# A change to a kernel

A Trainium2 kernel in raw Bass. Each change is traced through the code before it is run; then its result is given, and at the end why.

## The inputs

From the reference program:

~~~python
kernel_name = 'mk_sandwich_d2_jaxref_r4_0d4db4'
~~~

The reference program's inputs, by name, type and shape:

~~~text
L0_attn_x: float32 [2, 2048, 256]
L0_attn_rms1_w: float32 [256]
L0_attn_rms2_w: float32 [256]
L0_attn_W_in: float32 [1024, 256]
L0_attn_conv_w: float32 [512, 1, 4]
L0_attn_conv_b: float32 [512]
L0_attn_W_xproj: float32 [96, 512]
L0_attn_W_dt: float32 [512, 64]
L0_attn_b_dt: float32 [512]
L0_attn_A_log: float32 [512, 16]
L0_attn_D_skip: float32 [512]
L0_attn_W_out: float32 [256, 512]
L0_attn_W_router: float32 [8, 256]
L0_attn_gate_w: float32 [8, 512, 256]
L0_attn_up_w: float32 [8, 512, 256]
L0_attn_down_w: float32 [8, 256, 512]
L0_ffn_W_r: float32 [256, 256]
L0_ffn_W_k: float32 [256, 256]
L0_ffn_W_v: float32 [256, 256]
L0_ffn_mu_r: float32 [256]
L0_ffn_mu_k: float32 [256]
L1_attn_w_qkv: float32 [768, 256]
L1_attn_b_qkv: float32 [768]
L1_attn_w_o: float32 [256, 256]
L1_attn_b_o: float32 [256]
L1_ffn_ln1_weight: float32 [256]
L1_ffn_ln1_bias: float32 [256]
L1_ffn_ln2_weight: float32 [256]
L1_ffn_ln2_bias: float32 [256]
L1_ffn_qkv_weight: float32 [384, 256]
L1_ffn_proj_weight: float32 [256, 256]
L1_ffn_router_weight: float32 [8, 256]
L1_ffn_moe_w1: float32 [8, 256, 512]
L1_ffn_moe_w2: float32 [8, 512, 256]
~~~

## The kernel

This version passes the check below. Parts that the changes do not touch are left out, as marked.

~~~python
import concourse.bass as bass
from concourse import mybir
from contextlib import ExitStack
fp32 = mybir.dt.float32
bf16 = mybir.dt.bfloat16
i32 = mybir.dt.int32
u32 = mybir.dt.uint32
ALU = mybir.AluOpType
ACT = mybir.ActivationFunctionType
AX = mybir.AxisListType
P = 128
D = 256
DC = D // P
B, L = 2, 2048
TILES = B * L // P
BT = L // P
ED = 512
EC = ED // P
NS = 16
R = 64
KC = 4
T = 512
# ... lines 23 to 26 left out
FC = FF // P
# ... lines 28 to 36 left out
    def __init__(self, eng, sem, base=0, pad=None):
        self.eng, self.sem, self.n, self.base, self.pad = eng, sem, 0, base, pad
# ... lines 39 to 50 left out
    def sb(self, name, shape, dt=fp32):
        return self.ctx.enter_context(self.nc.sbuf_tensor(f"{self.tag}_{name}", shape, dt))
    def ps(self, name, shape, dt=fp32):
        return self.ctx.enter_context(self.nc.psum_tensor(f"{self.tag}_{name}", shape, dt))
    def sem(self, name):
        s = self.nc.alloc_semaphore(name=f"{self.tag}_{name}")
        self.sems.append(s)
        return s
# ... lines 59 to 96 left out
def mamba_phase(nc, io, per):
    H, LG, R2, ident = per.H, per.LG, per.R2, per.ident
    NBUF = 4
    with ExitStack() as ctx:
        m = Mem(nc, ctx, "a", per.sems)
        w_z = m.sb("w_z", [P, DC, ED])
        w_x = m.sb("w_x", [P, KC, DC, ED])
        w_proj = m.sb("w_proj", [P, EC, R + 2 * NS])
        w_dt = m.sb("w_dt", [R, ED])
        w_out = m.sb("w_out", [P, EC, D])
# ... lines 107 to 112 stand in the diff
        a_neg = m.sb("a_neg", [P, EC, NS])
        diag_d = m.sb("diag_d", [P, EC, P])
        halfneg = m.sb("halfneg", [P, TJ, 2])
        mv = m.sb("mv", [P, TJ, 2])
        st = m.sb("st", [P, TJ, 6])
        pad = m.sb("pad", [P, 8])
        pv = m.sb("pv", [P, TJ, 2])
        neg = m.sb("neg", [P, TJ])
# ... lines 121 to 129 left out
        hT = m.sb("hT", [P, DC, KC - 1 + T])
        halo = [m.sb(f"halo{s}", [P, DC, KC - 1]) for s in range(2)]
        xc = [m.sb(f"xc{s}", [P, EC, T]) for s in range(2)]
        z = [m.sb(f"z{s}", [P, EC, T]) for s in range(2)]
        delta = [m.sb(f"delta{s}", [P, EC, T]) for s in range(2)]
        u = [m.sb(f"u{s}", [P, EC, T]) for s in range(2)]
        b_bc = m.sb("b_bc", [P, NBUF, T])
        c_tok = [m.sb(f"c_tok{s}", [P, TJ, NS]) for s in range(2)]
        hs = [m.sb(f"hs{k}", [P, EC, T]) for k in range(NBUF)]
        carry = m.sb("carry", [P, 2, EC, NS])
        acc = [m.sb(f"acc{s}", [P, TJ, ED]) for s in range(2)]
        part = m.sb("part", [P, 2, TJ // 2, ED])
        w_m = hs[0][:, 0:DC, :]
# ... lines 143 to 145 left out
        fx = m.ps("fx", [P, T])
        fy = m.ps("fy", [P, T])
        s_w = m.sem("weights")
        s_wm = m.sem("conv_weights")
        s_wx = m.sem("tap_weights")
# ... lines 151 to 163 left out
        s_hn = m.sem("hn")
        s_xn = m.sem("layer_norm")
        s_halo = m.sem("halo")
        s_full = {"X": m.sem("x_task_full"), "Y": m.sem("y_task_full")}
        s_free = {"X": m.sem("x_task_free"), "Y": m.sem("y_task_free")}
        s_zc = m.sem("z_silu")
        s_xc = m.sem("xc")
# ... lines 171 to 176 stand in the diff
        s_ln = m.sem("ln")
        s_delta = m.sem("delta")
        s_u = m.sem("u")
        s_da = m.sem("dA")
        s_dbx = m.sem("dBx")
        s_scan = m.sem("scan")
        s_turn = m.sem("h_transposed")
# ... lines 184 to 195 left out
        EARLY = {2: ["f1"], 3: ["xc0.1"], 4: ["xc0.3"], 5: ["xc1.0"], 6: ["xc1.3"], 7: ["xc2.2"], 8: ["xc3.1"],
                 10: ["dt.2", "dt.3"], 11: ["d2", "d3"], 13: ["z0"], 14: ["z3"], 15: ["r"]}
        LATE = {1: ["y0", "f0"], 2: ["y1", "xc0.0"], 3: ["y2", "xc0.2"], 4: ["y3"], 5: ["xc1.1", "xc1.2"], 6: ["xc2.0", "xc2.1"],
                7: ["xc2.3", "xc3.0"], 8: ["xc3.2", "xc3.3"], 9: ["dt.0", "dt.1"], 10: ["d0", "d1"], 11: ["ct"], 12: ["o1"], 13: ["z1", "z2"],
                14: ["g0", "g1"]}
        BETWEEN = {12: ["o0"]}
        MID_ACT = {1: ["norms"], 2: ["f1"], 10: ["dt"], 11: ["d2", "d3"], 13: ["z0"], 14: ["x1", "z2", "z3"]}
        END_ACT = {0: ["moments"], 1: ["f0"], 4: ["xc0"], 5: ["own"], 6: ["xc1"], 7: ["xc2"], 8: ["silus"], 10: ["d0", "d1"],
                   11: ["exp", "round", "ct"], 12: ["ln"], 13: ["z1"], 14: ["g0", "g1"], 15: ["rows"]}
        LEAD, SHORT = 2, ()
# ... lines 206 to 212 stand in the diff
            return [t.split(".")[0] for t in names if side(t) == b and ("." not in t or t.endswith(".0"))]
        SEQ = {b: [t for n in range(NS) for t in first_parts(EARLY.get(n, []) + BETWEEN.get(n, []) + LATE.get(n, []), b)] for b in "XY"}
        FSEQ = {b: [t for t in FRONT if side(t) == b] for b in "XY"}
        OFF = (1, 3)
        ON = tuple(j for j in range(TJ) if j not in OFF)
        ND, NO, ADDS = len(ON), len(OFF), NS - 1
        def count(name, U):
            b = side(name)
            if U is None:
                return FSEQ[b].index(name) + 1
            return lin(U, len(SEQ[b]), len(FSEQ[b]) + SEQ[b].index(name) + 1)
        def h2T_of(s):
            return acc[s][:, 0:DC, :]
        def loaded(U, n):
            return lin(U, 16 * (NS // NBUF), 16 * (n // NBUF + 1))
        def turned(U, n, j):
            return lin(U, NS * TJ, TJ * n + j + 1 + TURNED)
        def summed_count(U, n, j):
            return lin(U, NS * ND, ND * n + ON.index(j) + 1 + ND)
        def part_count(U, n, j):
            return lin(U, NS * NO, NO * n + OFF.index(j) + 1 + NO)
# ... lines 234 to 240 stand in the diff
        def unit(i, hf):
            return (2, hf, i)
        def after(U):
            return (U[0], U[1] + 1, U[2])
        def before(U):
            return (U[0], U[1] - 1, U[2])
        block = ctx.enter_context(nc.Block())
        @block.sync
        def _(sp):
            xv = io["L0_attn_x"].rearrange("b (j p) d -> p (b j) d", p=P)
# ... lines 251 to 257 stand in the diff
            for t0, t1 in ((BT, BT + TJ), (TJ, BT), (BT + TJ, TILES)):
                sp.dma_start(H[:, t0:t1, :], xv[:, t0:t1, :]).then_inc(s_xr, 16)
            rv = io["norm_rows"].rearrange("(t p) d -> p t d", p=P)
            sp.sem_inc(s_rst, 16)
            def store_b(s, q):
                rows = slice(q * NS // 2, (q + 1) * NS // 2)
                sp.dma_start(io["b_rows"][s, rows, :], dbc[R + q * NS // 2:R + (q + 1) * NS // 2, :]).then_inc(s_bst, 16)
            def load_b(n, s):
                sp.dma_start(b_bc[:, n % NBUF, :], io["b_rows"][s, n:n + 1, :].broadcast_to([P, T])).then_inc(s_bl[n % NBUF], 16)
            sp.wait_ge(s_free["Y"], FSEQ["Y"].index("dt") + 1)
# ... lines 268 to 272 left out
            with sp.Fori(0, NB) as i:
                for hf in range(2):
                    U = unit(i, hf)
                    F = after(U)
                    for n in range(NS):
                        if n == NS - NBUF:
                            sp.wait_ge(s_free["Y"], count("dt", U))
                            store_b(1 - hf, 0)
                        sp.wait_ge(s_dbx, lin(U, 2 * NS, 2 * n + 2))
# ... lines 282 to 289 left out
            for k in range(NBUF):
                sp.wait_ge(s_bl[k], 16 * (2 * NB * (NS // NBUF) + 1))
# ... lines 292 to 295 left out
        def _(pool):
# ... lines 297 to 299 left out
            pool.memset(acc[1][:], 0.0).then_inc(s_const, 1)
            pool.memset(xc[1][:], 0.0).then_inc(s_prep, 1)
            pool.memset(part[:], 0.0).then_inc(s_const, 1)
            pool.wait_ge(s_const, 4)
            pool.sem_inc(s_prep, 1)
            def front_power(F, s):
# ... lines 306 to 308 left out
                pool.tensor_tensor(nb[s][:], pw[s][:], neg[:].unsqueeze(2).broadcast_to([P, TJ, 2]), ALU.mult).then_inc(s_pw, 1)
            def front_u(F, s, q):
                half = slice(2 * q, 2 * q + 2)
                pool.wait_ge(s_delta, lin(F, 2, q + 1))
                pool.tensor_tensor(u[s][:, half, :], delta[s][:, half, :], xc[s][:, half, :], ALU.mult).then_inc(s_u, 1)
# ... lines 314 to 322 left out
            def product(U, n, q, s):
                k, width = n % NBUF, 1 if n in SHORT else 2
                for c in range(2 * q, 2 * q + 2, width):
                    w = slice(c, c + width)
                    last = pool.tensor_tensor(hs[k][:, w, :], u[s][:, w, :], b_bc[:, k:k + 1, :].broadcast_to([P, width, T]), ALU.mult)
                last.then_inc(s_dbx, 1)
            def add(U, n, s):
                if n == 1:
                    return
                pool.wait_ge(s_part, part_count(U, n, OFF[-1]))
                pool.wait_ge(s_add, added_count(U, n, 1))
                pool.sem_inc(s_go, 1)
                pool.dma_start(acc[s][:, OFF[0]:TJ:2, :], part[:, n % 2], accum_op=ALU.add).then_inc(s_add, 16)
            F0 = (0, 0, None)
            front_power(F0, 0)
            for k in range(2):
# ... lines 339 to 350 stand in the diff
                    product(F0, n, q, 0)
            with pool.Fori(0, NB) as i:
                for hf in range(2):
                    U = unit(i, hf)
                    F = after(U)
                    tile0 = i * TJ + (BT - TJ if hf == 0 else 0)
                    for n in range(NS):
                        ahead = n + LEAD
                        if ahead == NS:
                            pool.wait_ge(s_u, lin(F, 2, 2))
                        pool.wait_ge(s_turn, lin(U, NS * TJ, TJ * (ahead - 2) + TURNED))
                        pool.wait_ge(s_carry, lin(U, NS, ahead - 2 + KEPT))
                        pool.wait_ge(s_bl[ahead % NBUF], loaded(U, ahead))
                        if n == 13:
                            pool.wait_ge(s_sub, lin(F, 2, 2))
# ... lines 366 to 375 left out
                        if n == 13:
                            pool.wait_ge(s_xc, lin(F, 1, 1))
                            pool.wait_ge(s_free[side("xc3")], count("xc3", U))
# ... lines 379 to 387 left out
        def _(act):
            link = Link(act, s_a)
            def moments(F):
# ... lines 391 to 393 left out
                act.activation(pv[:, :, 1], mv[:, :, 1], ACT.Copy, scale=1.0 + EPS_RMS, bias=EPS_LN * EPS_RMS).then_inc(s_pv, 1)
# ... lines 395 to 404 left out
            def evac(name, U, F, s, silu=False):
                b = side(name)
                ps = fx if b == "X" else fy
                done = s_free[b]
                act.wait_ge(s_full[b], count(name, U))
                k = int(name[-1]) if name[-1].isdigit() else 0
                if name in ("f0", "f1"):
                    act.activation(hT[:, k, KC - 1:], ps[:], ACT.Copy, scale=rms1[:, k:k + 1]).then_inc(done, 1)
                    if name == "f1":
                        act.wait_ge(s_free[side("f0")], count("f0", U))
                        act.wait_ge(s_free[side("f1")], count("f1", U))
                        act.activation(hT[:, :, 0:KC - 1], halo[s][:], ACT.Copy).then_inc(s_halo, 1)
                        act.wait_ge(s_halo, lin(F, 2, 1))
                        act.activation(halo[s][:], hT[:, :, T:], ACT.Copy).then_inc(s_halo, 1)
                elif name[:2] == "xc":
                    if silu:
                        act.activation(xc[s][:, k, :], ps[:], ACT.Silu, bias=conv_b[:, k:k + 1]).then_inc(done, 1)
                    else:
                        act.activation(xc[s][:, k, :], ps[:], ACT.Copy).then_inc(done, 1)
                elif name[0] == "z":
                    act.activation(z[s][:, k, :], ps[:], ACT.Copy).then_inc(done, 1)
                elif name == "dt":
                    if U is not None:
                        act.wait_ge(s_bst, lin(U, 32, 32))
                    act.activation(dbc[:], ps[0:R + 2 * NS, :], ACT.Copy).then_inc(done, 1)
                elif name[0] == "d":
                    act.activation(u[s][:, k, :], ps[:], ACT.Abs, bias=b_dt[:, k:k + 1]).then_inc(s_sp, 1)
                    act.activation(delta[s][:, k, :], ps[:], ACT.Relu, bias=b_dt[:, k:k + 1]).then_inc(done, 1)
                elif name == "ct":
                    act.activation(c_tok[s][:], ps[:, 0:TJ * ROWS].rearrange("p (a n) -> p a n", n=ROWS)[:, :, R + NS:],
                                   ACT.Copy).then_inc(done, 1)
                elif name in ("g0", "g1"):
                    act.activation(h2T_of(s)[:, k, :], ps[:], ACT.Copy, scale=per.rms2[:, k:k + 1]).then_inc(done, 1)
            def copy_x1(tile0):
                for j in range(TJ):
                    last = act.activation(x1[:, j, :], H[:, bass.ds(tile0 + j, 1), :].rearrange("p a d -> p (a d)"), ACT.Copy)
                last.then_inc(s_h1, 1)
            def norm_rows(tile0):
                for j in range(TJ):
                    last = act.activation(x1[:, j, :], H[:, bass.ds(tile0 + j, 1), :].rearrange("p a d -> p (a d)"), ACT.Copy,
                                          scale=R2[:, bass.ds(tile0 + j, 1)])
                last.then_inc(s_rows, 1)
            def gates(U, s):
                for name in ("z2", "z3"):
                    act.wait_ge(s_free[side(name)], count(name, before(U)))
                act.activation(z[s][:], z[s][:], ACT.Silu).then_inc(s_zc, 1)
            def silus(U, F, s):
                for c in range(EC - 1):
                    act.wait_ge(s_free[side(f"xc{c}")], count(f"xc{c}", U))
# ... lines 454 to 459 stand in the diff
            def softplus_round(F, s):
                act.wait_ge(s_sp, lin(F, EC + 1, EC + 1))
                act.activation(acc[s][:].rearrange("p a b -> p (a b)"), u[s][:].rearrange("p a b -> p (a b)"), ACT.Copy,
                               bias=1.0).then_inc(s_q, 1)
            def softplus_ln(F, s):
                act.wait_ge(s_fix, lin(F, 2, 2))
                act.activation(u[s][:], u[s][:], ACT.Ln, bias=1.0).then_inc(s_ln, 1)
            def factor(U, n, c, s):
                k = n % NS
                act.wait_ge(s_scan, lin(U, NS * EC, (n - 1) * EC + c + 1 + SCANNED))
                act.activation(dA[c][:], delta[s][:, c, :], ACT.Exp, scale=a_neg[:, c, k:k + 1]).then_inc(s_da, 1)
            def weighted(U, n, j, s):
# ... lines 472 to 475 left out
                if n == 1:
                    act.wait_ge(s_free[side("ct")], count("ct", before(U)))
# ... lines 478 to 482 left out
                act.activation(to, hT_ps[j % 2][:], ACT.Copy, scale=c_tok[s][:, j, k:k + 1]).then_inc(s_part, 1)
            F0 = (0, 0, None)
            moments(F0)
            act.wait_ge(s_pw, 1)
            norms(0, 0)
            act.wait_ge(s_w, N_WEIGHTS)
            act.wait_ge(s_prep, N_PREP - 1 - EC)
            act.sem_inc(s_zc, 1)
            act.sem_inc(s_part, NO)
            for name in FRONT:
                if name == "xc0":
                    link(act.activation(a_neg[:], a_log[:], ACT.Exp))
# ... lines 495 to 512 stand in the diff
            with act.Fori(0, NB) as i:
                for hf in range(2):
                    U = unit(i, hf)
                    F = after(U)
                    tile0 = i * TJ + (BT - TJ if hf == 0 else 0)
                    def task(name):
                        if name == "exp":
                            softplus_exp(F, 1 - hf)
                        elif name == "round":
                            softplus_round(F, 1 - hf)
                        elif name == "ln":
                            softplus_ln(F, 1 - hf)
                        elif name == "x1":
                            copy_x1(tile0)
                        elif name == "moments":
# ... lines 528 to 540 left out
                    for n in range(NS):
                        here = hf if n else 1 - hf
                        there = hf if n + 1 < NS else 1 - hf
                        if n == NS - 1:
                            act.wait_ge(s_delta, lin(F, 2, 2))
# ... lines 546 to 550 left out
                        if n == 14:
                            for o in ("o0", "o1"):
                                act.wait_ge(s_free[side(o)], count(o, U))
                        act.activation(carry[:, here, :, (n - 1) % NS], hs[(n - 1) % NBUF][:, :, T - 1],
                                       ACT.Copy).then_inc(s_carry, 1)
# ... lines 556 to 573 left out
            act.wait_ge(s_free["Y"], len(FSEQ["Y"]) + 2 * NB * len(SEQ["Y"]) + 2)
            act.wait_ge(s_rst, 16 * (2 * NB + 1))
            copy_x1(TILES - TJ)
            for name in ("g0", "g1"):
                k = int(name[-1])
                act.wait_ge(s_full["Y"], len(FSEQ["Y"]) + 2 * NB * len(SEQ["Y"]) + 3 + k)
                act.activation(h2T_of(1)[:, k, :], fy[:], ACT.Copy, scale=per.rms2[:, k:k + 1]).then_inc(s_free["Y"], 1)
# ... lines 581 to 583 left out
        def _(dve):
            dve.memset(hs[NBUF - 1][:], 0.0).then_inc(s_prep, 1)
# ... lines 586 to 593 left out
            def flat(t, q):
                return t[:].rearrange("p a b -> p (a b)")[:, q * 2 * T:(q + 1) * 2 * T]
            def softplus_fix(F, s):
                dve.wait_ge(s_q, lin(F, 1, 1))
                for q in range(2):
                    dve.scalar_tensor_tensor(out=flat(acc[s], q), in0=flat(acc[s], q), scalar=-1.0, in1=flat(u[s], q),
                                             op0=ALU.add, op1=ALU.subtract).then_inc(s_fix, 1)
            def softplus_sub(F, s):
                for q in range(2):
                    dve.wait_ge(s_fix, lin(F, 2, q + 1))
                    dve.tensor_tensor(flat(delta[s], q), flat(delta[s], q), flat(acc[s], q), ALU.subtract).then_inc(s_sub, 1)
            def softplus_add(F, s):
                dve.wait_ge(s_ln, lin(F, 1, 1))
                for q in range(2):
                    dve.wait_ge(s_sub, lin(F, 2, q + 1))
                    dve.tensor_tensor(flat(delta[s], q), flat(delta[s], q), flat(u[s], q), ALU.add).then_inc(s_delta, 1)
            def gated(U, c, s):
                b = side(f"y{c}")
                dve.wait_ge(s_full[b], count(f"y{c}", U))
                if c == 0:
                    dve.wait_ge(s_zc, lin(U, 1, 1))
                dve.tensor_tensor(z[s][:, c, :], (fx if b == "X" else fy)[:], z[s][:, c, :], ALU.mult).then_inc(s_free[b], 1)
# ... lines 616 to 631 left out
            def summed(U, n, j, s):
# ... lines 633 to 637 left out
                if k == 0:
                    if j == 0:
                        dve.wait_ge(s_free[side("ct")], count("ct", before(U)))
                    dve.tensor_scalar(acc[s][:, j, :], hT_ps[j % 2][:], weight, None, ALU.mult).then_inc(s_acc, 1)
                    return
                dve.wait_ge(s_acc, lin(U, NS * ND, ND * (n - 1) + ON.index(j) + 1 + ND))
                dve.scalar_tensor_tensor(out=acc[s][:, j, :], in0=hT_ps[j % 2][:], scalar=weight,
                                         in1=acc[s][:, j, :], op0=ALU.mult, op1=ALU.add).then_inc(s_acc, 1)
            F0 = (0, 0, None)
            dve.wait_ge(s_x, 16)
            stats(0)
            dve.wait_ge(s_wm, 32)
            for k in range(KC):
                last = dve.tensor_tensor(w_x[:, k, :, :], w_m, taps[:, k:k + 1, :].broadcast_to([P, DC, ED]), ALU.mult)
            last.then_inc(s_wx, 1)
            dve.memset(c_tok[1][:], 0.0).then_inc(s_prep, 1)
            for s in range(2):
                dve.memset(halo[s][:], 0.0).then_inc(s_prep, 1)
# ... lines 656 to 664 stand in the diff
            pre = link.n
            with dve.Fori(0, NB) as i:
                link = Link(dve, s_d, i * PER_D + pre, pad)
                for hf in range(2):
                    U = unit(i, hf)
                    F = after(U)
                    tile0 = i * TJ + (BT - TJ if hf == 0 else 0)
                    for n in range(NS):
                        k = n % NBUF
                        here = hf if n else 1 - hf
                        def scan(c):
                            if c % 2 == 0:
                                dve.wait_ge(s_dbx, lin(U, 2 * NS, 2 * n + c // 2 + 1))
                            dve.wait_ge(s_da, lin(U, NS * EC, n * EC + c + 1))
                            dve.tensor_tensor_scan(hs[k][:, c, :], dA[c][:], hs[k][:, c, :],
# ... lines 680 to 689 left out
                        if n == 13:
                            dve.wait_ge(s_full["X"], count("o1", U))
                            residual(1, fx, tile0).then_inc(s_free["X"], 1)
                        if n == 14:
                            dve.wait_ge(s_free["X"], count("o1", U))
# ... lines 695 to 701 left out
                        if n == 12:
                            softplus_fix(F, 1 - hf)
                            softplus_sub(F, 1 - hf)
                            dve.wait_ge(s_full["Y"], count("o0", U))
                            dve.wait_ge(s_xn, lin(U, 1, 1))
                            residual(0, fy, tile0).then_inc(s_free["Y"], 1)
                        if n == 15:
                            dve.wait_ge(s_full["Y"], count("r", U))
                            dve.wait_ge(s_rr, lin(U, 1, 1))
                            logits(fy, tile0).then_inc(s_free["Y"], 1)
# ... lines 712 to 720 left out
            for half in range(2):
                dve.wait_ge(s_full["Y"], y_end + 1 + half)
                residual(half, fy, t_end).then_inc(s_free["Y"], 1)
            dve.wait_ge(s_free["Y"], y_end + 2)
            link = Link(dve, s_d, NB * PER_D + pre, pad)
            rms_stats(t_end, 2 * NB + 1)
            dve.wait_ge(s_full["Y"], y_end + 5)
            dve.wait_ge(s_rr, 2 * NB + 1)
            logits(fy, t_end).then_inc(s_free["Y"], 1)
        @block.tensor
        def _(pe):
            pe.sem_inc(s_turn, TURNED)
            def output(ps, c, s):
                pe.matmul(ps[:], diag_d[:, c, :], xc[s][:, c, :], start=True, stop=False)
                for j in range(TJ):
                    last = pe.matmul(ps[:, j * P:(j + 1) * P], acc[s][:, j, c * P:(c + 1) * P], ident[:],
                                     start=False, stop=j == TJ - 1)
                return last
            def run(name, U, F, s, ps, part_=None):
                k = int(name[-1]) if name[-1].isdigit() else 0
                if name in ("f0", "f1"):
# ... lines 742 to 747 stand in the diff
                            last = pe.matmul(ps[:], w_x[:, q, d, k * P:(k + 1) * P], hT[:, d, q:q + T],
                                             start=q == 0 and d == 0, stop=q == KC - 1 and d == DC - 1)
                elif name[0] == "z":
                    for d in range(DC):
                        last = pe.matmul(ps[:], w_z[:, d, k * P:(k + 1) * P], hT[:, d, KC - 1:], start=d == 0, stop=d == DC - 1)
                elif name == "dt":
                    pe.wait_ge(s_xc, lin(F, 1, 1))
                    for c in range(EC) if part_ is None else (part_,):
                        last = pe.matmul(ps[0:R + 2 * NS, :], w_proj[:, c, :], xc[s][:, c, :], start=c == 0, stop=c == EC - 1)
                elif name == "ct":
                    for j in range(TJ):
                        last = pe.transpose(ps[:, j * ROWS:(j + 1) * ROWS], dbc[:, j * P:(j + 1) * P], ident[0:ROWS, 0:ROWS])
                elif name[0] == "d":
                    last = pe.matmul(ps[:], w_dt[:, k * P:(k + 1) * P], dbc[0:R, :], start=True, stop=True)
# ... lines 762 to 777 left out
            def task(name, U, F, s):
                whole, _, part_ = name.partition(".")
                b = side(name)
                if part_ in ("", "0"):
                    if not (U is None and count(whole, U) == 1):
                        pe.wait_ge(s_free[b], count(whole, U) + -1)
                    if whole == "xc0":
                        pe.wait_ge(s_halo, lin(F, 2, 2))
                    if whole in ("d0", "ct"):
                        pe.wait_ge(s_free[side("dt")], count("dt", U))
# ... lines 788 to 790 left out
                    if whole == "o0":
                        pe.wait_ge(s_free[side("y3")], count("y3", U))
                    if whole == "g0":
                        pe.wait_ge(s_h1, lin(U, 1, 1))
                    if whole == "r":
                        for g in ("g0", "g1"):
                            pe.wait_ge(s_free[side(g)], count(g, U))
                last = run(whole, U, F, s, fx if b == "X" else fy, int(part_) if part_ else None)
                if part_ in ("", str(KC - 1)):
                    last.then_inc(s_full[b], 1)
            def turn(U, n, j):
                q, m_ = (j - 2, n) if j >= 2 else (j + 2, n - 1)
                if q in ON:
                    pe.wait_ge(s_acc, lin(U, NS * ND, ND * m_ + ON.index(q) + 1 + ND))
                else:
                    pe.wait_ge(s_part, lin(U, NS * NO, NO * m_ + OFF.index(q) + 1 + NO))
                if j == 0:
                    pe.wait_ge(s_scan, lin(U, NS * EC, n * EC + SCANNED))
                for c in range(EC):
                    last = pe.transpose(hT_ps[j % 2][:, c * P:(c + 1) * P], hs[(n - 1) % NBUF][:, c, j * P:(j + 1) * P], ident[:])
# ... lines 811 to 820 stand in the diff
                    F = after(U)
                    for n in range(NS):
                        turn(U, n, 0)
                        turn(U, n, 1)
                        for name in EARLY.get(n, []):
                            task(name, U, F, 1 - hf)
                        turn(U, n, 2)
                        for name in BETWEEN.get(n, []):
# ... lines 829 to 837 left out
            pe.wait_ge(s_da, 2 * NB * NS * EC + EC)
            for c in range(EC):
                output(dA[c], c, 1).then_inc(s_yl, 1)
            pe.wait_ge(s_yg, EC)
            y_end = len(FSEQ["Y"]) + 2 * NB * len(SEQ["Y"])
            for q, name in enumerate(("o0", "o1", "g0", "g1", "r")):
                pe.wait_ge(s_free["Y"], y_end + q)
                if name == "g0":
                    pe.wait_ge(s_h1, 2 * NB + 1)
                run(name, None, F0, 1, fy).then_inc(s_full["Y"], 1)
def routing_phase(nc, io, per, tag, load_weights):
# ... lines 849 to 853 left out
    with ExitStack() as ctx:
# ... lines 855 to 864 left out
        before = m.sb("before", [P, P], bf16)
# ... lines 866 to 929 left out
        def _(act):
            act.wait_ge(s_mx, 1)
            act.activation(prob[:], prob[:], ACT.Exp).then_inc(s_e, 1)
            act.wait_ge(s_c, 9)
            for q in range(CH):
# ... lines 935 to 940 left out
                act.activation(marks[:, t, 0, :], in_col[:, t, :], ACT.Copy, scale=part[:, 0:1]).then_inc(s_lane, 1)
                act.wait_ge(s_off, q + 1)
                act.activation(in_row[:, q * PT:q * PT + BY_ACT, :], off_row[q % 2][:], ACT.Relu, scale=-1.0, bias=1.0).then_inc(s_row, 1)
        @block.vector
        def _(dve):
# ... lines 946 to 949 left out
            dve.tensor_tensor(prob[:], LG[:], wide(mx[:]), ALU.subtract).then_inc(s_mx, 1)
# ... lines 951 to 989 left out
            for q in range(CH):
                t = slice(q * PT, (q + 1) * PT)
                dve.tensor_tensor(in_col[:, t, :], lanes[:, 0:NP].unsqueeze(1).broadcast_to([P, PT, NP]),
                                  col[:, t].unsqueeze(2).broadcast_to([P, PT, NP]), ALU.is_equal).then_inc(s_col, 1)
# ... lines 994 to 1014 left out
        def _(pe):
            pe.wait_ge(s_c, 9)
            pe.wait_ge(s_pick, 1)
            flat = picks[:].rearrange("p a e -> p (a e)")
            pe.matmul(rank_ps[:], before[:], flat, start=True, stop=True)
            pe.matmul(total_ps[:], ones[:], flat, start=True, stop=True).then_inc(s_rank, 1)
# ... lines 1021 to 1027 left out
def moe_phase(nc, io, per, tag, w_up, w_gate, w_down, scale, shift):
    NSTEP = STEPS
    NX, LAG = 4, 6
    with ExitStack() as ctx:
# ... lines 1032 to 1037 left out
        hT = [m.sb(f"hT{k}", [P, FC, P]) for k in range(2)]
# ... lines 1039 to 1049 left out
        s_hT = m.sem("hT")
# ... lines 1051 to 1092 left out
        def _(act):
            def head(s, k, n):
                act.wait_ge(s_up, at(s, 1))
                if w_gate is not None:
                    if n is None or n >= 2:
                        act.wait_ge(s_hT, at(s, -1))
                    act.activation(gs[k][:], g_ps[k][:], ACT.Silu).then_inc(s_gs, 1)
                else:
                    if n is None or n >= 2:
                        act.wait_ge(s_y, at(s, -1))
                    act.activation(hT[k][:], u_ps[k][:], ACT.Gelu_apprx_tanh).then_inc(s_hT, 1)
            def gate_copy(s, k):
                e = act.value_load(per.plan[0:1, bass.ds(at(s), 1)], min_val=0, max_val=E - 1)
                act.activation(wg[k][:], w_gate[:, :, bass.ds(e * FF, FF)], ACT.Copy).then_inc(s_wg, 1)
# ... lines 1107 to 1115 left out
        def _(dve):
# ... lines 1117 to 1131 left out
            def body(s, k, n):
                x_in(s, k, n)
                if n != 0:
                    p, kp, np_ = (s[0], s[1] - 1, s[2]), 1 - k, None if n is None else n - 1
                    if w_gate is not None:
# ... lines 1137 to 1139 left out
                        dve.tensor_tensor(hT[kp][:], gs[kp][:], u_ps[kp][:], ALU.mult).then_inc(s_hT, 1)
# ... lines 1141 to 1143 left out
            if w_gate is not None:
# ... lines 1145 to 1147 left out
                dve.tensor_tensor(hT[kp][:], gs[kp][:], u_ps[kp][:], ALU.mult).then_inc(s_hT, 1)
# ... lines 1149 to 1188 left out
class Residual:
# ... lines 1190 to 1198 left out
        self.half = m.sb("r_neghalf", [P, TJ])
# ... lines 1200 to 1214 left out
        link(last, padded=True)
# ... lines 1216 to 1220 left out
    def constants(self, pool):
        pool.memset(self.half[:], -0.5).then_inc(self.s_half, 1)
        pool.wait_ge(self.s_half, 1)
    def inverse(self, pool, U, s):
        pool.wait_ge(self.s_mv, lin(U, 1, 1))
        pool.tensor_tensor(self.rs[s][:], self.v[s][:], self.half[:], ALU.pow).then_inc(self.s_pow, 1)
        pool.wait_ge(self.s_pow, lin(U, 1, 1))
        pool.tensor_tensor(self.nb[s][:], self.rs[s][:], self.neg[s][:], ALU.mult).then_inc(self.s_rs, 1)
    def scale(self, act, U, s):
        act.wait_ge(self.s_rs, lin(U, 1, 1))
        for j in range(TJ):
            last = act.activation(self.r[s][:, j, :], self.r[s][:, j, :], ACT.Identity,
                                  scale=self.rs[s][:, j:j + 1], bias=self.nb[s][:, j:j + 1])
        last.then_inc(self.s_sc, 1)
    def add(self, dve, link, U, s, t0, old=None):
# ... lines 1236 to 1245 left out
        link(last, padded=True)
        for j in range(TJ):
            last = dve.bn_aggr(self.agg2[:, j, :], self.st2[:, j, :])
        link(last, padded=True)
        dve.tensor_copy(self.per.MV[:, bass.ds(t0, TJ), :], self.agg2[:])
        last = dve.tensor_scalar(self.v2[s][:, 0, :], self.agg2[:, :, 1], EPS_LN, None, ALU.add)
# ... lines 1252 to 1259 left out
def combine_phase(nc, io, per, tag, x, x_in=None, store=None):
    NBUF = 3
# ... lines 1262 to 1335 left out
def mix_phase(nc, io, per, x, x_in, G):
# ... lines 1337 to 1339 left out
    NBUF = 3
    with ExitStack() as ctx:
# ... lines 1342 to 1344 left out
        half = m.sb("neghalf", [P, TJ])
# ... lines 1346 to 1367 left out
        s_w = m.sem("weights")
# ... lines 1369 to 1402 left out
        def flat(t):
            return t.rearrange("p a d -> p (a d)")
        @block.sync
        def _(sp):
            for t, n in ((w_r, "w_r"), (w_k, "w_k"), (w_v, "w_v"), (mu, "mu")):
                sp.dma_start(t[:], io[n]).then_inc(s_w, 16)
# ... lines 1409 to 1474 left out
        def _(act):
# ... lines 1476 to 1479 left out
            def scale(k, u, r):
# ... lines 1481 to 1591 left out
        def _(pe):
# ... lines 1593 to 1598 left out
            pe.wait_ge(s_w, 64)
# ... lines 1600 to 1637 left out
def attention_matrix_phase(nc, io, per, G):
    with ExitStack() as ctx:
# ... lines 1640 to 1655 left out
        s_w = m.sem("weights")
        s_c = m.sem("const")
        s_pe = m.sem("product")
# ... lines 1659 to 1663 left out
        def _(sp):
            for t, n in ((w_kT, "att_w_kT"), (w_vT, "att_w_vT"), (w_q, "att_w_q"), (w_oT, "att_w_oT"),
                         (b_rows, "att_b_rows"), (b_q, "att_b_q")):
                sp.dma_start(t[:], io[n]).then_inc(s_w, 16)
            sp.wait_ge(s_w, N_W)
# ... lines 1669 to 1673 left out
        def _(dve):
# ... lines 1675 to 1690 left out
            dve.wait_ge(s_w, N_W)
# ... lines 1692 to 1701 left out
        def _(pe):
            pe.wait_ge(s_w, N_W)
            def product(b, lhsT, rhs, extra=None):
                for o in range(DC):
                    for c in range(DC):
                        last = pe.matmul(q_ps[b][:, o, :], lhsT[:, c, o * P:(o + 1) * P], rhs[:, c, :],
                                         start=c == 0, stop=c == DC - 1 and extra is None)
                    if extra is not None:
                        last = extra(b, o)
                return last
# ... lines 1712 to 1738 left out
def attend_phase(nc, io, per, x):
# ... lines 1740 to 1745 left out
    with ExitStack() as ctx:
        m = Mem(nc, ctx, "p", per.sems)
        w_qkv = m.sb("w_qkv", [P, DC, D + 2 * KV])
        w_proj = m.sb("w_proj", [P, DC, D])
# ... lines 1750 to 1753 left out
        half = m.sb("neghalf", [P, 2 * Q])
# ... lines 1755 to 1789 left out
        s_w = m.sem("weights")
# ... lines 1791 to 1807 left out
        s_q = m.sem("qkv_psum")
# ... lines 1809 to 1832 left out
        def _(sp):
            for t, n in ((w_qkv, "w_qkv"), (w_proj, "w_proj"), (ln_w, "ln1_w"), (ln_b, "ln1_b"), (w_router, "w_router1"),
                         (per.ln2_w, "ln2_w"), (per.ln2_b, "ln2_b")):
                sp.dma_start(t[:], io[n]).then_inc(s_w, 16)
            sp.wait_ge(s_w, 16 * 7)
# ... lines 1838 to 1846 left out
        def _(pool):
            pool.memset(ones[:], 1.0).then_inc(s_c, 1)
            pool.memset(half[:], -0.5).then_inc(s_c, 1)
# ... lines 1850 to 1855 left out
            for n in range(N + LATE_R):
# ... lines 1857 to 1862 left out
                if has(n) and not has(n - LATE_P - 1):
                    s = n % 2
                    pool.wait_ge(s_mv, n + 1)
                    pool.tensor_tensor(r_rs[s][:], r_v[s][:], half[:], ALU.pow).then_inc(s_pow, 1)
# ... lines 1867 to 1873 left out
                if has(n) and has(n - LATE_P - 1):
                    s = n % 2
                    pool.wait_ge(s_mv, n + 1)
                    pool.tensor_tensor(r_rs[s][:], r_v[s][:], half[:], ALU.pow).then_inc(s_pow, 1)
# ... lines 1878 to 1884 left out
        def _(act):
# ... lines 1886 to 1893 left out
            def copy_applied(U, b):
                act.wait_ge(s_l, B * U + b + 1)
                act.activation(halves(r[U % 2][:])[:, b, :], l_ps[:].rearrange("p k d -> p (k d)"), ACT.Copy).then_inc(s_lc, 1)
            act.wait_ge(s_row, 1)
            for b in range(B):
                act.activation(row[b][:], o_ps[b][:], ACT.Copy).then_inc(s_rowc, 1)
            copy_turned("l", 0, aT[0])
            act.wait_ge(s_w, 16 * 7)
            for n in range(N + LATE_R):
# ... lines 1903 to 1911 left out
                if has(n - 1):
                    act.wait_ge(s_rs, n)
                    s = (n - 1) % 2
                    for q in range(2 * Q):
                        last = act.activation(r[s][:, q, :], r[s][:, q, :], ACT.Identity, scale=r_rs[s][:, q:q + 1],
                                              bias=r_nb[s][:, q:q + 1])
                    last.then_inc(s_sc, 1)
                if has(p):
                    if p >= 1:
                        act.wait_ge(s_q, Q * p)
# ... lines 1922 to 1924 left out
                if has(p):
                    if p >= 2:
                        act.wait_ge(s_att, p - 1)
                    for q in range(Q):
                        act.wait_ge(s_q, Q * p + q + 1)
                        act.activation(qkv[p % 2][:, q, :], q_ps[q][:], ACT.Copy).then_inc(s_qc, 1)
# ... lines 1931 to 1945 left out
                if has(p):
                    act.wait_ge(s_sh, p + 1)
                    act.activation(ex[:], sh[:], ACT.Exp, scale=float(HD) ** -0.5).then_inc(s_ex, 1)
        @block.vector
        def _(dve):
# ... lines 1951 to 2000 left out
            for n in range(N + LATE_R):
# ... lines 2002 to 2063 left out
                if has(p):
                    dve.wait_ge(s_d, c_mx)
                    dve.tensor_tensor(sh[:], sc[:], mx[:].unsqueeze(1).broadcast_to(wide), ALU.subtract).then_inc(s_sh, 1)
# ... lines 2067 to 2084 left out
        def _(pe):
# ... lines 2086 to 2111 left out
            pe.wait_ge(s_w, 16 * 7)
            for n in range(N + LATE_R):
# ... lines 2114 to 2125 left out
                if has(p):
                    copied("p", p)
                    for q in range(Q):
# ... lines 2129 to 2136 left out
                        last.then_inc(s_q, 1)
# ... lines 2138 to 2165 left out
def _layout(inputs):
    import numpy as np
    g = {k: np.asarray(v) for k, v in inputs.items()}
    def kmaj(w):
        k, n = w.shape
        return np.ascontiguousarray(w.reshape(k // 128, 128, n).transpose(1, 0, 2))
    def feat(v):
        return np.ascontiguousarray(v.reshape(-1, 128).T)
    o = {"L0_attn_x": g["L0_attn_x"]}
# ... lines 2175 to 2180 stand in the diff
    o["w_proj0"] = kmaj(xp)
    o["w_dt"] = np.ascontiguousarray(g["L0_attn_W_dt"].T)
    o["b_dt"], o["d_skip"] = feat(g["L0_attn_b_dt"]), feat(g["L0_attn_D_skip"])
    o["w_out"] = kmaj(g["L0_attn_W_out"].T)
    o["w_router0"] = kmaj(g["L0_attn_W_router"].T)
    def experts(w):
        e, k, n = w.shape
# ... lines 2188 to 2191 left out
    for n in "rkv":
        o[f"w_{n}"] = kmaj(g[f"L0_ffn_W_{n}"].T)
# ... lines 2194 to 2219 left out
def program(nc, io):
    with ExitStack() as ctx:
# ... lines 2222 to 2227 left out
        X = late.sb("residual", [P, TILES, D])
# ... lines 2229 to 2255 left out
~~~

## The check

Each version is built for the chip and then run in the instruction-level simulator with its race detector on. The run must end, and the outputs must be finite and agree with the reference within bounds. A version can fail by a data race, a semaphore race, a deadlock, NaN or inf, wrong values, a read of memory that it has not written, or a refusal by the build. The simulator fills memory that was never written with NaN and refuses most reads of bytes that still belong to an earlier tile.

## Change 1, to the kernel above

~~~diff
--- before.py
+++ after.py
@@ -107,6 +107,7 @@
         w_router = m.sb("w_router", [P, DC, E])
         rms1 = m.sb("rms1", [P, DC])
         conv_b = m.sb("conv_b", [P, EC])
+        conv_t = m.sb("conv_t", [P, EC, KC])
         b_dt = m.sb("b_dt", [P, EC])
         d_skip = m.sb("d_skip", [P, EC])
         a_log = m.sb("a_log", [P, EC, NS])
@@ -171,6 +172,8 @@
         s_bst = m.sem("b_rows_stored")
         s_bl = [m.sem(f"b_loaded{k}") for k in range(NBUF)]
         s_sp = m.sem("softplus_parts")
+        s_first = m.sem("first_softplus_half")
+        s_silu = m.sem("first_silu")
         s_q = m.sem("softplus_rounded")
         s_fix = m.sem("softplus_fix")
         s_sub = m.sem("softplus_fixed")
@@ -206,7 +209,7 @@
         NEXT_ACT = {3: ["gates"]}
         LONG_END = (8, 10, 11)
         ON_X = ("f0", "f1", "xc0", "xc1", "xc3", "d0", "d2", "ct", "o1", "z1", "z3", "g1")
-        FRONT = ["f0", "f1", "xc0", "xc1", "xc2", "xc3", "dt", "d0", "d1", "d2", "d3", "ct", "z0", "z1", "z2", "z3"]
+        FRONT = ["f0", "f1", "xc0", "xc2", "xc1", "xc3", "dt", "d0", "d1", "d2", "d3", "ct", "z0", "z1", "z2", "z3"]
         def side(name):
             return "X" if name.split(".")[0] in ON_X else "Y"
         def first_parts(names, b):
@@ -234,7 +237,7 @@
         def added_count(U, n, back=0):
             return lin(U, 16 * ADDS, 16 * ((n - 1 if n > 1 else 0) + 3 - back))
         ROWS = R + 2 * NS
-        N_WEIGHTS = 16 * 11
+        N_WEIGHTS = 16 * 12
         N_PREP = 1 + EC + 7
         PER_D = 2 * (2 + 2)
         SCANNED, TURNED, KEPT = EC, 8, 2 * NS
@@ -251,7 +254,7 @@
             sp.dma_start(H[:, 0:TJ, :], xv[:, 0:TJ, :]).then_inc(s_x, 16)
             sp.dma_start(w_m, io["w_in"][:, :, 0:ED]).then_inc(s_wm, 16)
             sp.dma_start(taps[:], io["conv_w"]).then_inc(s_wm, 16)
-            for t, n in ((rms1, "rms1"), (conv_b, "conv_b"), (w_proj, "w_proj0"), (w_dt, "w_dt"), (b_dt, "b_dt"),
+            for t, n in ((rms1, "rms1"), (conv_b, "conv_b"), (conv_t, "conv_t"), (w_proj, "w_proj0"), (w_dt, "w_dt"), (b_dt, "b_dt"),
                          (a_log, "a_log"), (d_skip, "d_skip"), (w_out, "w_out"), (per.rms2, "rms2"), (w_router, "w_router0")):
                 sp.dma_start(t[:], io[n]).then_inc(s_w, 16)
             sp.dma_start(w_z[:], io["w_in"][:, :, ED:]).then_inc(s_w, 16)
@@ -339,12 +342,10 @@
                 pool.dma_start(acc[1][:, OFF[0]:TJ:2, :], part[:, k], accum_op=ALU.add).then_inc(s_add, 16)
                 pool.wait_ge(s_add, 16 * (k + 1))
             pool.wait_ge(s_xc, 1)
-            for q in range(2):
-                front_u(F0, 0, q)
-                if q == 0:
-                    pool.wait_ge(s_bl[0], 16)
-                pool.wait_ge(s_u, q + 1)
-                product(F0, 0, q, 0)
+            front_u(F0, 0, 1)
+            pool.wait_ge(s_bl[0], 16)
+            pool.wait_ge(s_u, 2)
+            product(F0, 0, 1, 0)
             for n in range(1, LEAD):
                 pool.wait_ge(s_bl[n], 16)
                 for q in range(2):
@@ -454,6 +455,34 @@
                     last = act.activation(xc[s][:, c, :], xc[s][:, c, :], ACT.Silu, bias=conv_b[:, c:c + 1])
                 last.then_inc(s_xc, 1)
                 evac("xc3", U, F, s, silu=True)
+            def first_taps_silu(name):
+                k = int(name[-1])
+                act.wait_ge(s_free[side(name)], count(name, None))
+                act.activation(xc[0][:, k, :], xc[0][:, k, :], ACT.Silu, bias=conv_b[:, k:k + 1]).then_inc(s_silu, 1)
+            def first_exp_round(q):
+                half = slice(2 * q, 2 * q + 2)
+                act.wait_ge(s_sp, 2 * q + 2)
+                e = act.activation(u[0][:, half, :], u[0][:, half, :], ACT.Exp, scale=-1.0)
+                if q == 0:
+                    e.then_inc(s_first, 1)
+                    act.wait_ge(s_first, 1)
+                else:
+                    e.then_inc(s_sp, 1)
+                    act.wait_ge(s_sp, EC + 1)
+                r = act.activation(acc[0][:].rearrange("p a b -> p (a b)")[:, q * 2 * T:(q + 1) * 2 * T],
+                                   u[0][:].rearrange("p a b -> p (a b)")[:, q * 2 * T:(q + 1) * 2 * T], ACT.Copy, bias=1.0)
+                if q == 0:
+                    r.then_inc(s_first, 1)
+                else:
+                    r.then_inc(s_q, 1)
+            def first_ln(q):
+                half = slice(2 * q, 2 * q + 2)
+                act.wait_ge(s_fix, q + 1)
+                e = act.activation(u[0][:, half, :], u[0][:, half, :], ACT.Ln, bias=1.0)
+                if q == 0:
+                    e.then_inc(s_first, 1)
+                else:
+                    e.then_inc(s_ln, 1)
             def softplus_exp(F, s):
                 act.wait_ge(s_sp, lin(F, EC + 1, EC))
                 act.activation(u[s][:], u[s][:], ACT.Exp, scale=-1.0).then_inc(s_sp, 1)
@@ -495,18 +524,22 @@
                     act.activation(a_neg[:], a_neg[:], ACT.Copy, scale=-1.0).then_inc(s_prep, 1)
                     for c in range(EC):
                         act.activation(diag_d[:, c, :], ident[:], ACT.Copy, scale=d_skip[:, c:c + 1]).then_inc(s_prep, 1)
+                if name == "d2":
+                    first_exp_round(0)
                 if name == "ct":
-                    softplus_exp(F0, 0)
-                    softplus_round(F0, 0)
+                    first_exp_round(1)
+                    for q in range(2):
+                        first_ln(q)
                 if name == "z0":
-                    softplus_ln(F0, 0)
                     for c in range(EC):
                         act.wait_ge(s_delta, c // 2 + 1)
                         act.activation(dA[c][:], delta[0][:, c, :], ACT.Exp, scale=a_neg[:, c, 0:1]).then_inc(s_da, 1)
-                evac(name, None, F0, 0, silu=True)
+                if name[:2] == "xc":
+                    first_taps_silu(name)
+                else:
+                    evac(name, None, F0, 0)
                 if name == "xc3":
-                    for b in "XY":
-                        act.wait_ge(s_free[b], max(FSEQ[b].index(t) for t in ("xc2", "xc3") if t in FSEQ[b]) + 1)
+                    act.wait_ge(s_silu, EC)
                     act.sem_inc(s_xc, 1)
             for b in "XY":
                 act.wait_ge(s_free[b], len(FSEQ[b]))
@@ -656,9 +689,42 @@
             dve.memset(carry[:], 0.0).then_inc(s_carry, KEPT)
             dve.sem_inc(s_scan, SCANNED)
             dve.sem_inc(s_acc, ND)
-            softplus_fix(F0, 0)
-            softplus_sub(F0, 0)
-            softplus_add(F0, 0)
+            dve.wait_ge(s_w, N_WEIGHTS)
+            for name in ("xc0", "xc2", "xc1", "xc3"):
+                c = int(name[-1])
+                ps = fx if side(name) == "X" else fy
+                dve.wait_ge(s_full[side(name)], count(name, None))
+                link(dve.tensor_scalar(xc[0][:, c, :], ps[:], conv_t[:, c, KC - 1:KC], None, ALU.mult))
+                for back in range(1, KC):
+                    tap = KC - 1 - back
+                    last = dve.scalar_tensor_tensor(out=xc[0][:, c, back:], in0=ps[:, 0:T - back], scalar=conv_t[:, c, tap:tap + 1],
+                                                    in1=xc[0][:, c, back:], op0=ALU.mult, op1=ALU.add)
+                    if back < KC - 1:
+                        link(last)
+                last.then_inc(s_free[side(name)], 1)
+            for q in range(2):
+                if q == 0:
+                    dve.wait_ge(s_first, 2)
+                else:
+                    dve.wait_ge(s_q, 1)
+                dve.scalar_tensor_tensor(out=flat(acc[0], q), in0=flat(acc[0], q), scalar=-1.0, in1=flat(u[0], q),
+                                         op0=ALU.add, op1=ALU.subtract).then_inc(s_fix, 1)
+                dve.wait_ge(s_fix, q + 1)
+                dve.tensor_tensor(flat(delta[0], q), flat(delta[0], q), flat(acc[0], q), ALU.subtract).then_inc(s_sub, 1)
+            for q in range(2):
+                if q == 0:
+                    dve.wait_ge(s_first, 3)
+                else:
+                    dve.wait_ge(s_ln, 1)
+                dve.wait_ge(s_sub, q + 1)
+                dve.tensor_tensor(flat(delta[0], q), flat(delta[0], q), flat(u[0], q), ALU.add).then_inc(s_delta, 1)
+                if q == 0:
+                    dve.wait_ge(s_delta, 1)
+                    dve.tensor_tensor(flat(u[0], 0), flat(delta[0], 0), flat(xc[0], 0), ALU.mult).then_inc(s_u, 1)
+            dve.wait_ge(s_bl[0], 16)
+            dve.wait_ge(s_u, 1)
+            link(dve.tensor_tensor(hs[0][:, 0:2, :], u[0][:, 0:2, :], b_bc[:, 0:1, :].broadcast_to([P, 2, T]), ALU.mult))
+            dve.sem_inc(s_dbx, 1)
             dve.wait_ge(s_free[side("ct")], FSEQ[side("ct")].index("ct") + 1)
             dve.wait_ge(s_prep, N_PREP)
             dve.wait_ge(s_xr, 48)
@@ -742,6 +808,9 @@
                     pe.wait_ge(s_hn, lin(F, 1, 1))
                     for j in range(TJ):
                         last = pe.transpose(ps[:, j * P:(j + 1) * P], hn[:, j, k * P:(k + 1) * P], ident[:])
+                elif name[:2] == "xc" and U is None:
+                    for d in range(DC):
+                        last = pe.matmul(ps[:], w_m[:, d, k * P:(k + 1) * P], hT[:, d, KC - 1:], start=d == 0, stop=d == DC - 1)
                 elif name[:2] == "xc":
                     for q in range(KC) if part_ is None else (part_,):
                         for d in range(DC):
@@ -811,10 +880,11 @@
                 last.then_inc(s_turn, 1)
             F0 = (0, 0, None)
             pe.wait_ge(s_w, N_WEIGHTS)
-            pe.wait_ge(s_wx, 1)
+            pe.wait_ge(s_wm, 32)
             for name in FRONT:
                 task(name, None, F0, 0)
             pe.wait_ge(s_prep, N_PREP)
+            pe.wait_ge(s_wx, 1)
             with pe.Fori(0, NB) as i:
                 for hf in range(2):
                     U = unit(i, hf)
@@ -2175,6 +2245,7 @@
     o["w_in"] = kmaj(g["L0_attn_W_in"].T)
     o["rms1"], o["rms2"] = feat(g["L0_attn_rms1_w"]), feat(g["L0_attn_rms2_w"])
     o["conv_w"] = np.ascontiguousarray(np.broadcast_to(g["L0_attn_conv_w"][:, 0, :].T, (128, KC, ED)))
+    o["conv_t"] = kmaj(g["L0_attn_conv_w"][:, 0, :])
     o["conv_b"] = feat(g["L0_attn_conv_b"])
     o["a_log"] = kmaj(g["L0_attn_A_log"])
     xp = g["L0_attn_W_xproj"].T
~~~

### Trace

1. The hunks in order.
 - New SBUF tile `conv_t` [P, EC, KC], 64 bytes per partition. New semaphores `s_first`, `s_silu`.
 - `FRONT` runs xc2 before xc1. `N_WEIGHTS` goes from 16*11 to 16*12, with one more weight DMA.
 - Pool: the prologue keeps only half q=1 of `front_u` and of `product` for n=0.
 - ACT: new `first_taps_silu`, `first_exp_round`, `first_ln`. The prologue softplus is split in halves, and `s_xc` follows `s_silu`.
 - DVE: applies conv taps from `fx`/`fy` into `xc[0]`, does the softplus parts by halves, and computes `u[0]` half 0 and `hs[0][:, 0:2, :]` with one `s_dbx` increment.
 - PE: the first xc tasks use `w_m` directly. The `s_wm` wait comes first and `s_wx` is waited before the loop.
 - `_layout` gains `conv_t`.

2. Weights. The printed loop had 10 tensors plus `w_z`, which is 11. Now there are 11 plus `w_z`, so 192 is the right total. `kmaj` of a [512, 4] array gives [128, 4, 4], matching `conv_t[:, c, tap]`. DVE reads it only after `dve.wait_ge(s_w, N_WEIGHTS)`.

3. Is the convolution the same in value? The old form sums `w_x[:, q]` against `hT[:, d, q:q+T]`; q=3 is the current token. The new form projects with `w_m` on `hT[:, d, KC-1:]`, scales by tap 3, then adds taps 2, 1, 0 shifted by 1, 2, 3. Missing early terms correspond to the zero halo of the first chunk. Columns `back:` of the output pair with `0:T-back`, equal lengths 511, 510, 509. Each step has one PSUM input, legal for DVE, and `link` separates the dependent in-place steps.

4. Do the fx/fy counts hold? FSEQ X is f0, f1, xc0, xc1, xc3, ..., and Y starts xc2, dt. PE issues xc0 after `s_free["X"]` reaches 2. DVE makes it 3, and xc1 waits for 3. DVE, ACT silus and PE all use the order xc0, xc2, xc1, xc3. A bank is rewritten only after DVE's last tap read, so no bank is shared in flight.

5. `w_m` is `hs[0][:, 0:DC, :]`, i.e. chunks 0 and 1. Can its new PE reads meet an overwrite? Pool's remaining n=0 product writes chunks 2 and 3. DVE writes chunks 0 and 1 only after having waited on `s_full` for all four xc tasks, so PE reads are finished. DVE's own `w_x` reads come before, with linked instructions between. `s_wx` is waited by PE before its loop uses `w_x`. Closed.

6. Softplus values. ACT: d0, d1 raise `s_sp` to 2. Exp of half 0 makes `s_first` 1, and the rounding copy makes it 2. d2, d3 bring `s_sp` to 4, and Exp of half 1 makes 5, the expected EC+1. Copy gives `s_q`=1. DVE half 0 waits `s_first`>=2 and raises `s_fix` to 1, and `first_ln(0)` waits that and makes `s_first` 3. Half 1 goes through `s_q`, `s_fix`=2, `s_ln`=1. All prologue totals match before: `s_fix` 2, `s_sub` 2, `s_delta` 2. No cycle: ACT's ln(0) needs fix 0, while DVE's fix 1 needs only `s_q`, already issued by ACT.

7. `s_u` now has two producers. DVE raises it for half 0, between its `s_delta` 1 and `s_delta` 2 instructions. Pool's `front_u(F0, 0, 1)` waits `s_delta`>=2 before its own increment. The Trainium skill (PSUM page) states that the VectorE queue is strict FIFO, so DVE's comes first and Pool's second. DVE's `wait_ge(s_u, 1)` thus names its own write.

8. `s_dbx` also has two producers now. Is there a similar order? DVE issues its product, links, then `dve.sem_inc(s_dbx, 1)`. Pool runs `product(F0, 0, 1, 0)` (+1), waits `s_bl[1]`>=16, then `product(F0, 1, 0, 0)` (+1) and `product(F0, 1, 1, 0)` (+1). Pool's waits since `s_delta`>=2 are `s_bl[0]`, `s_u`>=2 (met by DVE's earlier multiply plus its own), and `s_bl[1]`. None follows DVE's `hs[0]` product, which sits after the `s_delta` 2 instruction. So DVE's increment can fall anywhere relative to Pool's three.

9. Who waits on intermediate values? Sync, at n=0 of the first trip, has `sp.wait_ge(s_dbx, lin(U, 2 * NS, 2 * n + 2))`, value 2. It can be met by {DVE, Pool n=0} or by {Pool n=0, Pool n=1 q=0} with DVE's missing. Value 4 at n=1 needs all prologue increments (DVE 1, Pool 3), or Pool's next product in place of DVE's. DVE's `scan(0)` waits for 1, already supplied by its own increment, though Pool's may have supplied it first. Its wait for 2 at c=2 does imply Pool's first half, since DVE's is certain by then.

10. What does Sync's wait protect? `load_b` refills `b_bc[:, n % NBUF, :]`, and the `s_dbx` wait is where the previous use of a slot is known to be finished. DVE's new product reads `b_bc[:, 0:1, :]`. With the wait met by two Pool increments, slot 0 may be considered free while DVE still reads. The lines after the wait (282 to 289) are left out, so the exact refill is not printed. The wait itself is printed and its meeting set is ambiguous. In the old code Pool alone raised `s_dbx` in its order, so 2 always meant both halves of n=0.

11. Timing probably puts DVE's product ahead of Pool's second one, so values would come out right, but no semaphore says so.

12. Forecast: softplus, convolution, counts and aliasing close. The fault is the `s_dbx` pair of unordered increments from Pool and DVE, with Sync waiting for 2. It appears first as a semaphore race; the consequent data race on `b_bc` slot 0 would be behind it.

Verdict before the run: it fails with a semaphore race (chance of passing: 24 in 100).

### Result

The version failed with a semaphore race.

~~~text
SemaphoreRace: SP (I-112) waits for semaphore $141 a_dBx >= 2, which can be met by DVE (I-2376) (incremented it to 1), Pool (I-307) (incremented it to 2) and also by Pool (I-307) (incremented it to 2), Pool (I-309) (incremented it to 3), Pool (I-310) (incremented it to 4), Pool (I-329) (incremented it to 5): on hardware the wait may pass after either.
~~~

## Trying a fix

Steps 8 to 10 found it. DVE (I-2376) is `dve.sem_inc(s_dbx, 1)`, and Pool's I-307, I-309, I-310 are its prologue products. SP (I-112) waits for 2, which Pool can supply without DVE. Pool's increments have to follow DVE's, so Pool must wait for it.

~~~diff
--- before.py
+++ after.py
@@ -346,4 +346,5 @@
             pool.wait_ge(s_bl[0], 16)
             pool.wait_ge(s_u, 2)
+            pool.wait_ge(s_dbx, 1)
             product(F0, 0, 1, 0)
             for n in range(1, LEAD):
~~~

Pool has raised nothing on `s_dbx` before the new wait, so only DVE's increment meets it. Counts 2, 3 and 4 then come from Pool in order, and no total changes. DVE's product needs `s_bl[0]` and its own `s_u` increment, neither of which depends on that Pool product, so no cycle appears. The main risk is a second fault hidden by the first, perhaps in `s_u`, also raised by both engines, or in lines left out. Chance of passing: 84 in 100.

The patched version passed the check.

The run confirms that one wait on Pool cures the fault: with it DVE's increment comes first, and Pool's follow in order. The patched version was not run on a chip. It gives up the overlap of Pool's half-1 product of n=0 with DVE's half-0 product. `s_u` still has two producers, and the check accepted their order. That the first `s_bl[0]` load needs nothing from Pool's product rests on left-out lines; the run ended without a deadlock.

## Why change 1 failed

The deciding rule comes from the message: different sets of increments must not be able to meet one wait. An increment that a wait did not count is safe when it is ordered after that wait or after the increments that were counted. Before the change Pool alone made both halves, and its program order protected Sync's wait.

On a chip the wait could pass while DVE still reads `b_bc[:, 0:1, :]`. Whether the DMA behind the wait refills that slot stands in lines left out, so harm is plausible but unclear and not run.

The trace in hindsight. The forecast was right, and steps 8 and 9 decided it. The second set in the message lists only Pool increments, the last of them, I-329, beyond the three of the prologue.

Step 7 rests on an inference: strict FIFO is a statement about the queue, and the step reads completion order of the `s_u` increments from it. The patched version leaves both `s_u` producers in place and passed, so the check accepts that order; no chip run tested it. Step 10 rested on left-out lines for the refill of slot 0, and the results do not settle it. Step 11 guessed at timing: the message counts DVE's increment as the first, so the simulated run went that way, which says nothing sure about a chip. The possible data race on slot 0, named behind the first fault, did not show in the patched version, where a count of 2 again implies that DVE's read is done.

To carry over. When part of one engine's work moves to another engine that raises the same semaphore, list every increment set that can meet each wait on it, and look for what orders each increment that a wait does not count after that wait or after the increments that it counts.
